# Macaron block: half feed-forward, linear attention by blocks, half feed-forward

A Trainium2 kernel in raw Bass, and a series of changes to it. Each change is traced through the code, then its result is given.

The kernel cuts the tokens into four chunks of four 128-row tiles, and each chunk passes through a half-weighted feed-forward layer, an eight-head linear attention over blocks of 32 tokens, and a second half-weighted feed-forward layer. One loop of 32 steps, one for each head of each chunk, runs the attention, and the `fill` functions insert pieces of the feed-forward work of other chunks into its steps on TensorE, ScalarE and VectorE. TensorE writes PSUM banks such as `GA`, `GB` and `GC`, which are reused many times; ScalarE and VectorE read them, GpSimd does normalization and bias work, and the sync queue moves data by DMA. Counting semaphores such as `x3_ready`, `y_sum` and `xn_lo` are the only order between engines, so every wait names a count that follows from how often the producer has been called.

## The inputs

The reference program's inputs, by name, type and shape:

~~~text
L0_attn_x: float32 [4, 512, 128]
L0_attn_w_qkv: float32 [384, 128]
L0_attn_w_out: float32 [128, 128]
L0_attn_b_out: float32 [128]
L0_attn_proj: float32 [8, 16, 128]
L0_ffn_W1: float32 [128, 512]
L0_ffn_b1: float32 [512]
L0_ffn_W2: float32 [512, 128]
L0_ffn_b2: float32 [128]
~~~

## The kernel

This version passes the check below. Parts that the changes do not touch are left out, as marked.

~~~python
from contextlib import ExitStack
import concourse.bass as bass
from concourse import mybir
F32 = mybir.dt.float32
F32R = mybir.dt.float32r
ALU = mybir.AluOpType
ACT = mybir.ActivationFunctionType
P = 128
D = 128
INTER = 512
NI = INTER // P
HEADS = 8
HD = D // HEADS
F = 128
BLOCK = 32
NB = P // BLOCK
VW = HD + 1
HALF = HEADS // 2
TERMS = 4
HI_HI, LO_HI, HI_LO, ONE = range(TERMS)
KROWS = TERMS * HD
FEAT_BUFS = 3
EPS = 1e-5
Z_EPS = 1e-8
TILES = (4, 4, 4, 4)
NC = len(TILES)
FIRST = tuple(sum(TILES[:c]) for c in range(NC))
NT = max(TILES)
END = TILES[-1]
A_SETS = ((0, 0, TILES[0] // 2), (0, TILES[0] // 2, TILES[0])) + tuple((c, 0, TILES[c]) for c in range(1, NC))
B_SETS = tuple((c, 0, TILES[c]) for c in range(NC - 1)) + ((NC - 1, 0, END // 2), (NC - 1, END // 2, END))
SETS = (A_SETS, A_SETS, B_SETS)
VECTOR_SETS = (range(0, 3), range(0, 2), range(NC - 1, NC + 1))
ALL = sum(TILES)
CHUNK = NT * P
def macaron_kernel(nc, x, w_qkv, w_out, b_out, proj, W1, b1, W2, b2, out):
    x_tiles = x.rearrange("b n d -> (b n) d").rearrange("(t p) d -> p t d", p=P)
    out_tiles = out.rearrange("b n d -> (b n) d").rearrange("(t p) d -> p t d", p=P)
    with ExitStack() as ctx:
        def sb(name, shape, dt=F32):
            return ctx.enter_context(nc.sbuf_tensor(name, shape, dt))
        def sem(name):
            return ctx.enter_context(nc.semaphore(name))
# ... lines 44 to 92 left out
        wide = [ctx.enter_context(nc.psum_tensor(f"wide{i}", [P, 2, 512], F32)) for i in range(2)]
        SO = ctx.enter_context(nc.psum_tensor("SO", [P, 512], F32))[:, :]
        GA, GB, GC = [ctx.enter_context(nc.psum_tensor(f"G{i}", [P, 512], F32))[:, :] for i in range(3)]
        S = SO[:, 0:NT * BLOCK]
        O = SO[:, P:P + HALF * NB * VW]
# ... lines 98 to 156 left out
        def wait(eng, semaphore, count):
            if count > 0:
                eng.wait_ge(semaphore, count)
        def rows(c):
            return slice(FIRST[c], FIRST[c] + TILES[c])
        def tokens(c):
            return slice(0, TILES[c] * P)
        def set_tiles(k, u):
            c, a, b = SETS[k][u]
            return c, range(a, b), slice(a * P, b * P)
        def normed_before(k, u):
            return sum(b - a for v, (_, a, b) in enumerate(SETS[k][:u]) if v in VECTOR_SETS[k])
        def normed_on_pool(k, u):
            return sum(1 for v in range(u) if v not in VECTOR_SETS[k])
        def set_of(c):
            return c + 1
        block = ctx.enter_context(nc.Block())
        @block.sync
        def _(sp):
            def move_qk(c):
                def spread_rows(source, g, term):
                    sp.dma_start(qk_packed[term::TERMS, c % 2, g * HALF:(g + 1) * HALF, tokens(c)].bitcast(F32),
                                 source[:, g, tokens(c)].bitcast(F32)).then_inc(qk_moved[g], 16)
                wait(sp, feat_sum, HEADS * (c - 1))
                for g in range(2):
                    wait(sp, qk_hi_ready, 2 * c + g + 1)
                    spread_rows(qk_hi, g, HI_HI)
                    spread_rows(qk_hi, g, HI_LO)
                    wait(sp, qk_lo_ready, 2 * c + g + 1)
                    spread_rows(qk_lo, g, LO_HI)
            def store(u):
                c, tiles, _ = set_tiles(2, u)
                wait(sp, x3_ready, u + 1)
                sp.dma_start(out_tiles[:, FIRST[c] + tiles.start:FIRST[c] + tiles.stop, :],
                             x3[:, c % 2, tiles.start:tiles.stop, :]).then_inc(stored[c % 2], 16)
            def load_x(c):
                sp.dma_start(x_in[:, rows(c), :], x_tiles[:, rows(c), :]).then_inc(x_loaded[c], 16)
            def place_proj(source, term):
                for g in range(2):
                    sp.dma_start(proj_padded[g * KROWS + term:(g + 1) * KROWS:TERMS, g, :, :].bitcast(F32),
                                 source[:, :, :].bitcast(F32)).then_inc(proj_moved, 16)
            def move_ones(slot):
                sp.dma_start(qk_packed[ONE::TERMS, slot, :, :].bitcast(F32),
                             sixteenth[:, :].rearrange("p (a n) -> p a n", a=1).broadcast_to([P // TERMS, HEADS, CHUNK])
                             ).then_inc(ones_moved[slot], 16)
# ... lines 202 to 228 left out
            for i in range(2):
                sp.wait_ge(stored[i], 16 * ((NC + 1 - i) // 2 + (1 if i == (NC - 1) % 2 else 0)))
        @block.tensor
        def _(pe):
            def turn_normed(k, u, bank):
                c, tiles, _ = set_tiles(k, u)
                for n, t in enumerate(tiles):
                    if u in VECTOR_SETS[k]:
                        wait(pe, xn_ready[k], normed_before(k, u) + n + 1)
                    elif n == 0:
                        wait(pe, xn_pool[k], normed_on_pool(k, u) + 1)
                    mm = pe.transpose(bank[:, t * P:(t + 1) * P], xn[k][:, t, :], ident[:, :])
                mm.then_inc(turned[k], 1)
            def ffn_up(f, u, i, bank):
                k, cols = 2 * f, slice(i * P, (i + 1) * P)
                _, _, part = set_tiles(k, u)
                if i == 0:
                    wait(pe, xn_lo[k], u + 1)
                pe.matmul(bank[:, part], w1_hi[:, cols], xnT_hi[k][:, part], start=True, stop=False)
                pe.matmul(bank[:, part], w1_lo[:, cols], xnT_hi[k][:, part], start=False, stop=False)
                pe.matmul(bank[:, part], w1_hi[:, cols], xnT_lo[k][:, part], start=False, stop=True).then_inc(hidden_sum[f], 1)
            def ffn_down(f, u, i, bank):
                _, tiles, _ = set_tiles(2 * f, u)
                wait(pe, hidden_ready[f], NI * u + i + 1)
                for t in tiles:
                    mm = pe.matmul(bank[:, t * D:(t + 1) * D], hidden[f][:, i, t * P:(t + 1) * P], w2[:, i, :],
                                   start=(i == 0 and t == tiles[0]), stop=(i == NI - 1 and t == tiles[-1]))
                if i == NI - 1:
                    mm.then_inc(y_sum[f], 1)
            def qk_product(u, g, bank):
                c, tiles, part = set_tiles(1, u)
                wait(pe, xn_hi[1], u + 1)
                mm = pe.matmul(bank[:, part], wqk[:, g, :], xnT1[:, part], start=True, stop=True)
                if tiles.stop == TILES[c]:
                    mm.then_inc(qk_sum, 1)
            def v_product(c, bank):
                for t in range(TILES[c]):
                    mm = pe.matmul(bank[:, t * D:(t + 1) * D], xnT1[:, t * P:(t + 1) * P], wv_out[:, 0, :],
                                   start=True, stop=True)
                mm.then_inc(v_sum, 1)
            def feature_product(n):
                c, h = divmod(n, HEADS)
                if h % HALF == 0:
                    wait(pe, qk_moved[h // HALF], 3 * 16 * (c + 1))
                for s in range(2):
                    mm = pe.matmul(wide[n % 2][:, s, tokens(c)], proj_padded[:, s, h, :],
                                   qk_packed[:, c % 2, h, tokens(c)], start=True, stop=True)
                mm.then_inc(feat_sum, 1)
            def score(n):
                c = n // HEADS
                wait(pe, feat_ready, n + 1)
                for t in range(TILES[c]):
                    for j in range(NB):
                        tok = slice(t * P + j * BLOCK, t * P + (j + 1) * BLOCK)
                        mm = pe.matmul(S[j * BLOCK:(j + 1) * BLOCK, t * BLOCK:(t + 1) * BLOCK],
                                       feat[:, n % FEAT_BUFS, 1, tok], feat[:, n % FEAT_BUFS, 0, tok],
                                       start=True, stop=True)
                mm.then_inc(scored, 1)
# ... lines 287 to 294 left out
                col = (h % HALF) * NB * VW
                for t in range(TILES[c]):
                    mm = pe.matmul(O[t * BLOCK:(t + 1) * BLOCK, col:col + NB * VW], scores_sb[:, n % 2, t, :],
                                   v_blocks[:, c % 2, t, h, :, :].rearrange("p j w -> p (j w)"),
                                   start=True, stop=True)
                mm.then_inc(mixed, 1)
            def turn_attn(c, bank):
                q = TILES[c] * BLOCK
                wait(pe, attn_ready, 2 * c + 2)
                for j in range(NB):
                    mm = pe.transpose(bank[:, j * q:(j + 1) * q],
                                      attn[0:q, j, :, :].rearrange("p h d -> p (h d)"), ident[0:q, 0:q])
                mm.then_inc(attn_turned, 1)
            def out_product(u, bank):
                c, tiles, _ = set_tiles(2, u)
                wait(pe, attnT_ready, c + 1)
                for t in tiles:
                    mm = pe.matmul(bank[:, t * D:(t + 1) * D],
                                   attnT[:, t, :, :].rearrange("p j q -> p (j q)"), wv_out[:, 1, :],
                                   start=True, stop=True)
                mm.then_inc(out_sum, 1)
            def keep_busy(times):
                for _ in range(times):
                    pe.matmul(W0B[:, 0:P], ident[:, :], ident[:, :], start=True, stop=True)
            def fill_before(c, s):
                if s == 5 and c < 2:
                    ffn_down(0, set_of(c + 2), 2, GC)
                if s == 5 and c == 2:
                    ffn_down(1, 0, 1, GC)
                if s == 5 and c == 3:
                    ffn_down(1, 1, 1, GA)
            def fill_first(c, s):
                u = set_of(c + 2)
                if s == 0 and c == 1:
                    ffn_up(0, u, 0, GA)
                if s == 1 and c == 0:
                    ffn_up(0, u, 1, GA)
                if s == 1 and c == 1:
                    wait(pe, x1_ready, u)
                    turn_attn(0, GC)
                    ffn_up(0, u, 1, GB)
                if s == 2 and c == 0:
                    wait(pe, x1_ready, u)
                    turn_normed(1, u - 1, GB)
                    wait(pe, hidden_ready[0], NI * u + 2)
                    ffn_up(0, u, 2, GA)
                if s == 2 and c == 1:
                    wait(pe, hidden_ready[0], NI * u + 2)
                    turn_normed(1, u - 1, GB)
                    out_product(0, GC)
                    ffn_up(0, u, 2, GA)
                if s == 3:
                    qk_product(u - 1, 0, GB)
                    if c == 1:
                        wait(pe, x2_ready, 1)
                    qk_product(u - 1, 1, GC)
                    wait(pe, hidden_ready[0], NI * u + 3)
                    ffn_up(0, u, 3, GA)
                if s == 4:
                    wait(pe, hidden_ready[0], NI * u + 4)
                    v_product(c + 1, GA)
                    wait(pe, qk_lo_ready, 2 * (c + 1) + 2)
                    ffn_down(0, u, 0, GC)
                    ffn_down(0, u, 1, GC)
                if s == 5:
                    ffn_down(0, u, 3, GC)
                if s == 5 and c == 0:
                    wait(pe, qk_lo_ready, 4)
                    turn_normed(0, set_of(3), GB)
                if s == 6 and c == 1:
                    turn_normed(2, 0, GB)
            def fill_third(s):
                if s == 0:
                    ffn_up(1, 0, 0, GA)
                if s == 1:
                    wait(pe, x1_ready, set_of(3) + 1)
                    turn_attn(1, GC)
                    ffn_up(1, 0, 1, GB)
                if s == 2:
                    wait(pe, hidden_ready[1], 2)
                    turn_normed(1, set_of(3), GB)
                    out_product(1, GC)
                    ffn_up(1, 0, 2, GA)
                if s == 3:
                    qk_product(set_of(3), 0, GB)
                    wait(pe, x2_ready, 2)
                    qk_product(set_of(3), 1, GC)
                    wait(pe, hidden_ready[1], 3)
                    ffn_up(1, 0, 3, GA)
                if s == 4:
                    wait(pe, hidden_ready[1], 4)
                    v_product(3, GA)
                    wait(pe, qk_lo_ready, 2 * 3 + 2)
                    ffn_down(1, 0, 0, GC)
                if s == 5:
                    turn_normed(2, 1, GB)
                    ffn_down(1, 0, 2, GC)
                if s == 6:
                    ffn_down(1, 0, 3, GC)
            def fill_fourth(s):
                if s == 0:
                    ffn_up(1, 1, 0, GA)
                if s == 1:
                    wait(pe, x3_ready, 1)
                    turn_attn(2, GC)
                    ffn_up(1, 1, 1, GB)
                if s == 2:
                    out_product(2, GC)
                    wait(pe, hidden_ready[1], NI + 1)
                    ffn_up(1, 1, 2, GA)
                if s == 3:
                    wait(pe, hidden_ready[1], NI + 2)
                    ffn_up(1, 1, 3, GB)
                if s == 4:
                    wait(pe, hidden_ready[1], NI + 3)
                    ffn_down(1, 1, 0, GA)
                if s == 6:
                    ffn_down(1, 1, 2, GA)
                    wait(pe, hidden_ready[1], NI * 2)
                    turn_normed(2, 2, GB)
                if s == 7:
                    ffn_down(1, 1, 3, GA)
                    wait(pe, x2_ready, 3)
                    ffn_up(1, 2, 0, GC)
            def fill(c, s):
                if c < 2:
                    fill_first(c, s)
                elif c == 2:
                    fill_third(s)
                else:
                    fill_fourth(s)
            pe.wait_ge(ident_set, 1)
            keep_busy(11)
            pe.wait_ge(w_loaded[W_B1], 16)
            pe.transpose(SO[:, 0:NI], b1_rows[:, :], ident[0:NI, 0:NI]).then_inc(b1_turned, 1)
            turn_normed(0, 0, GA)
            turn_normed(0, 1, GB)
            pe.wait_ge(w_loaded[W_QKV], 16)
            for s in range(3):
                pe.transpose(W1A[:, s * D:(s + 1) * D], wqkv_rows[:, s, :], ident[:, :])
            pe.wait_ge(w_loaded[W_OUT], 16)
            pe.transpose(W1A[:, 3 * D:4 * D], wout_rows[:, :], ident[:, :]).then_inc(w_turned, 1)
            pe.wait_ge(w1_lo_ready, 1)
            pe.wait_ge(b1_ready, 1)
            for i, bank in enumerate((W0A, W0B, GC, SO)):
                ffn_up(0, 0, i, bank)
            for i, bank in enumerate((W1B, GA, GB)):
                ffn_up(0, 1, i, bank)
            pe.wait_ge(hidden_ready[0], 1)
            ffn_up(0, 1, 3, W0A)
            pe.wait_ge(w_loaded[W_W2], 16)
            pe.wait_ge(hidden_ready[0], 2)
            for i in range(NI):
                ffn_down(0, 0, i, W0B)
            turn_normed(0, 2, GC)
            for i in range(NI):
                ffn_down(0, 1, i, SO)
            for i, bank in enumerate((W1B, GA, GB)):
                ffn_up(0, 2, i, bank)
            pe.wait_ge(x1_ready, 1)
            turn_normed(1, 0, W0B)
            ffn_up(0, 2, 3, W0A)
            pe.wait_ge(x1_ready, 2)
            turn_normed(1, 1, SO)
            pe.wait_ge(hidden_ready[0], NI * 2 + 3)
            ffn_down(0, 2, 0, GB)
            pe.wait_ge(wqk_ready, 2)
            pe.wait_ge(wv_ready, 1)
            for u in range(2):
                qk_product(u, 0, W1A)
                qk_product(u, 1, W1B)
            v_product(0, SO)
            for i in range(1, NI):
                ffn_down(0, 2, i, GB)
            turn_normed(0, 3, GA)
            pe.wait_ge(padding_set, 2)
            pe.wait_ge(proj_moved, 16 * 6)
            pe.wait_ge(ones_moved[0], 16)
            feature_product(0)
            pe.wait_ge(qk_lo_ready, 2)
            feature_product(1)
            ffn_up(0, 3, 0, GC)
            pe.wait_ge(v_spread, NB)
            for n in range(HEADS * NC):
                c, h = divmod(n, HEADS)
                divided = h % HALF == 1
                if not divided:
                    if n:
                        mix(n - 1)
                    score(n)
                if n + 2 < HEADS * NC:
                    if n + 2 == HEADS:
                        pe.wait_ge(ones_moved[1], 16)
                    wait(pe, feat_ready, n + 1)
                    feature_product(n + 2)
                if divided:
                    fill_before(c, h)
                    mix(n - 1)
                    score(n)
                fill(c, h)
            mix(HEADS * NC - 1)
            ffn_up(1, NC - 2, 1, GB)
            pe.wait_ge(feat_ready, HEADS * NC)
            ffn_up(1, NC - 2, 2, W0A)
            pe.wait_ge(hidden_ready[1], NI * (NC - 2) + 1)
            turn_attn(NC - 1, GC)
            ffn_up(1, NC - 2, 3, W0B)
            out_product(NC - 1, SO)
            out_product(NC, GC)
            pe.wait_ge(x3_ready, NC - 2)
            for i in range(NI):
                ffn_down(1, NC - 2, i, GA)
            turn_normed(2, NC - 1, GB)
            pe.wait_ge(x2_ready, NC)
            turn_normed(2, NC, SO)
            for i, bank in enumerate((W1A, W1B, W0A, W0B)):
                ffn_up(1, NC - 1, i, bank)
            pe.wait_ge(x2_ready, NC + 1)
            ffn_up(1, NC, 0, GC)
            ffn_up(1, NC, 1, GB)
            pe.wait_ge(hidden_ready[1], NI * (NC - 1) + 1)
            ffn_up(1, NC, 2, W1A)
            pe.wait_ge(hidden_ready[1], NI * (NC - 1) + 2)
            ffn_up(1, NC, 3, W1B)
            pe.wait_ge(xn_lo[2], NC + 1)
            for i in range(NI):
                ffn_down(1, NC - 1, i, SO)
            pe.wait_ge(x3_ready, NC - 1)
            for i in range(NI):
                ffn_down(1, NC, i, GA)
        @block.scalar
        def _(act):
            def normed_hi(k, u, bank):
                _, _, part = set_tiles(k, u)
                wait(act, turned[k], u + 1)
                nc.scalar.copy(xnT_hi[k][:, part], bank[:, part]).then_inc(xn_hi[k], 1)
            def normed_copy(u, bank):
                _, _, part = set_tiles(1, u)
                wait(act, turned[1], u + 1)
                nc.scalar.copy(xnT1[:, part], bank[:, part]).then_inc(xn_hi[1], 1)
            def relu(f, u, i, bank):
                _, _, part = set_tiles(2 * f, u)
                wait(act, hidden_sum[f], NI * u + i + 1)
                nc.scalar.activation(hidden[f][:, i, part], bank[:, part], ACT.Relu,
                                     bias=b1_cols[:, i:i + 1]).then_inc(hidden_ready[f], 1)
            def qk_hi_copy(c, g, bank):
                wait(act, qk_sum, 2 * c + g + 1)
                wait(act, qk_moved[g], 3 * 16 * c)
                nc.scalar.copy(qk_hi[:, g, tokens(c)], bank[:, tokens(c)]).then_inc(qk_hi_ready, 1)
            def v_spreading(c, bank, part):
                wait(act, v_sum, c + 1)
                wait(act, mixed, HEADS * (c - 1))
                for j in part:
                    nc.scalar.mul(v_blocks[:, c % 2, 0:TILES[c], :, j, 0:HD].rearrange("p t h d -> p (t h) d"),
                                  bank[:, tokens(c)].rearrange("p (th d) -> p th d", d=HD),
                                  own_block[:, j:j + 1]).then_inc(v_spread, 1)
            def exp(n):
                c = n // HEADS
                wait(act, feat_sum, n + 1)
                nc.scalar.activation(expo[:, n % 2, :, tokens(c)], wide[n % 2][:, :, tokens(c)], ACT.Exp,
                                     bias=minus_one[:, 0:1]).then_inc(exp_done, 1)
            def scores_copy(n):
                c = n // HEADS
                wait(act, scored, n + 1)
                nc.scalar.copy(scores_sb[:, n % 2, 0:TILES[c], :].rearrange("p t q -> p (t q)"),
                               S[:, 0:TILES[c] * BLOCK]).then_inc(scores_out, 1)
            def attn_copy(c, bank):
                wait(act, attn_turned, c + 1)
                wait(act, out_sum, c)
                nc.scalar.copy(attnT[:, 0:TILES[c], :, :].rearrange("p t j q -> p j t q"),
                               bank[:, tokens(c)].rearrange("p (j t q) -> p j t q", j=NB, q=BLOCK)).then_inc(attnT_ready, 1)
            def fill_first(c, s):
                u = set_of(c + 2)
                if s == 0 and c:
                    relu(0, u, 0, GA)
                if s == 1 and c == 0:
                    relu(0, u, 1, GA)
                if s == 1 and c == 1:
                    attn_copy(0, GC)
                    relu(0, u, 1, GB)
                if s == 2:
                    normed_copy(u - 1, GB)
                    relu(0, u, 2, GA)
                if s == 3:
                    qk_hi_copy(c + 1, 0, GB)
                    qk_hi_copy(c + 1, 1, GC)
                    relu(0, u, 3, GA)
                if s == 4:
                    v_spreading(c + 1, GA, range(0, 2))
                if s == 5:
                    v_spreading(c + 1, GA, range(2, NB))
                if s == 5 and c == 0:
                    normed_hi(0, set_of(3), GB)
                if s == 6 and c == 1:
                    normed_hi(2, 0, GB)
            def fill_third(s):
                if s == 0:
                    relu(1, 0, 0, GA)
                if s == 1:
                    attn_copy(1, GC)
                    relu(1, 0, 1, GB)
                if s == 2:
                    normed_copy(set_of(3), GB)
                    relu(1, 0, 2, GA)
                if s == 3:
                    qk_hi_copy(3, 0, GB)
                    qk_hi_copy(3, 1, GC)
                    relu(1, 0, 3, GA)
                if s == 4:
                    v_spreading(3, GA, range(0, 2))
                if s == 5:
                    v_spreading(3, GA, range(2, NB))
                if s == 5:
                    normed_hi(2, 1, GB)
            def fill_fourth(s):
                if s == 0:
                    relu(1, 1, 0, GA)
                if s == 1:
                    attn_copy(2, GC)
                    relu(1, 1, 1, GB)
                if s == 2:
                    relu(1, 1, 2, GA)
                if s == 3:
                    relu(1, 1, 3, GB)
                if s == 6:
                    normed_hi(2, 2, GB)
                if s == 7:
                    relu(1, 2, 0, GC)
            def fill(c, s):
                if c < 2:
                    fill_first(c, s)
                elif c == 2:
                    fill_third(s)
                else:
                    fill_fourth(s)
            act.dma_start(b1_rows[:, :], b1.rearrange("(i p) -> i p", p=P)).then_inc(w_loaded[W_B1], 16)
            act.dma_start(proj_small[:, :, :], proj.rearrange("h d f -> d h f")).then_inc(w_loaded[W_PROJ], 16)
            act.wait_ge(pool_set, 1)
            nc.scalar.mul(minus_one[:, :], minus_half[:, 0:1], 2.0).then_inc(minus_one_set, 1)
            act.wait_ge(masks_set, 1)
            nc.scalar.copy(v_blocks[:, :, :, :, :, HD].rearrange("p s t h j -> p (s t h) j"),
                           own_block[:, :].rearrange("p (a j) -> p a j", a=1).broadcast_to([P, 2 * NT * HEADS, NB])
                           ).then_inc(tails_set, 1)
            act.wait_ge(w_loaded[W_PROJ], 16)
            nc.scalar.copy(proj_hi[:, :, :], proj_small[:, :, :]).then_inc(proj_hi_ready, 1)
            act.wait_ge(w_loaded[W_W1], 16)
            nc.scalar.copy(w1_hi[:, :], w1[:, :]).then_inc(w1_hi_ready, 1)
            act.wait_ge(b1_turned, 1)
            nc.scalar.copy(b1_cols[:, :], SO[:, 0:NI]).then_inc(b1_ready, 1)
            normed_hi(0, 0, GA)
            normed_hi(0, 1, GB)
            act.wait_ge(b1_ready, 1)
            for i, bank in enumerate((W0A, W0B, GC, SO)):
                relu(0, 0, i, bank)
            for i, bank in enumerate((W1B, GA, GB, W0A)):
                relu(0, 1, i, bank)
            normed_hi(0, 2, GC)
            act.wait_ge(wqk_ready, 2)
            nc.scalar.copy(wv_out[:, :, :].rearrange("p s d -> p (s d)"), W1A[:, 2 * D:4 * D]).then_inc(wv_ready, 1)
            for i, bank in enumerate((W1B, GA, GB)):
                relu(0, 2, i, bank)
            normed_copy(0, W0B)
            normed_copy(1, SO)
            relu(0, 2, 3, W0A)
            qk_hi_copy(0, 0, W1A)
            qk_hi_copy(0, 1, W1B)
            v_spreading(0, SO, range(NB))
            act.wait_ge(minus_one_set, 1)
            normed_hi(0, 3, GA)
            exp(0)
            exp(1)
            relu(0, 3, 0, GC)
            for n in range(HEADS * NC):
                c, h = divmod(n, HEADS)
                if h % HALF != 1:
                    scores_copy(n)
                if n + 2 < HEADS * NC:
                    exp(n + 2)
                if h % HALF == 1:
                    scores_copy(n)
                fill(c, h)
            relu(1, NC - 2, 1, GB)
            attn_copy(NC - 1, GC)
            relu(1, NC - 2, 2, W0A)
            relu(1, NC - 2, 3, W0B)
            normed_hi(2, NC - 1, GB)
            normed_hi(2, NC, SO)
            for i, bank in enumerate((W1A, W1B, W0A, W0B)):
                relu(1, NC - 1, i, bank)
            for i, bank in enumerate((GC, GB, W1A, W1B)):
                relu(1, NC, i, bank)
        @block.vector
        def _(dve):
            def norm_stats(k, u, src):
                _, tiles, _ = set_tiles(k, u)
                n, base, part = len(tiles), 3 * u, slice(tiles.start, tiles.stop)
                wait(dve, turned[k], u - 1 if len(tiles) < NT else u)
                for t in range(n):
                    bn = nc.vector.bn_stats(stats[k][:, tiles[t], :], src[:, t, :])
                bn.then_inc(stat_part[k], 1)
                wait(dve, stat_part[k], base + 1)
                for t in tiles:
                    bn = nc.vector.bn_aggr(moments[k][:, t, :], stats[k][:, t, :])
                bn.then_inc(stat_part[k], 1)
                wait(dve, stat_part[k], base + 2)
                nc.vector.tensor_scalar(var_eps[k][:, part], moments[k][:, part, 1], EPS, None, ALU.add).then_inc(stat_part[k], 1)
            def norm_apply(k, u, src):
                _, tiles, _ = set_tiles(k, u)
                wait(dve, rstd_ready[k], u + 1)
                wait(dve, turned[k], u - 1 if len(tiles) < NT else u)
                for n, t in enumerate(tiles):
                    nc.vector.tensor_scalar(xn[k][:, t, :], src[:, n, :], moments[k][:, t, 0:1],
                                            rstd[k][:, t:t + 1], ALU.subtract, ALU.mult).then_inc(xn_ready[k], 1)
            def normed_lo(k, u, bank):
                _, _, part = set_tiles(k, u)
                wait(dve, xn_hi[k], u + 1)
                nc.vector.tensor_tensor(xnT_lo[k][:, part], bank[:, part], xnT_hi[k][:, part].bitcast(F32),
                                        ALU.subtract).then_inc(xn_lo[k], 1)
            def qk_lo_part(c, g, bank):
                wait(dve, qk_hi_ready, 2 * c + g + 1)
                wait(dve, qk_moved[g], 3 * 16 * c)
                nc.vector.tensor_tensor(qk_lo[:, g, tokens(c)], bank[:, tokens(c)], qk_hi[:, g, tokens(c)].bitcast(F32),
                                        ALU.subtract).then_inc(qk_lo_ready, 1)
            def feature(n):
                c = n // HEADS
                wait(dve, exp_done, n + 1)
                wait(dve, scored, n + 1 - FEAT_BUFS)
                nc.vector.scalar_tensor_tensor(
                    out=feat[:, n % FEAT_BUFS, :, tokens(c)], in0=expo[:, n % 2, :, tokens(c)], scalar=1.0,
                    in1=wide[n % 2][:, :, tokens(c)], op0=ALU.min, op1=ALU.max).then_inc(feat_ready, 1)
# ... lines 725 to 740 left out
            def add_half(dst, src, bank, k, u, ready):
                c, tiles, part = set_tiles(k, u)
                nc.vector.scalar_tensor_tensor(out=dst[:, tiles.start:tiles.stop, :],
                                               in0=bank[:, part].rearrange("p (t d) -> p t d", d=D), scalar=0.5,
                                               in1=src[:, FIRST[c] + tiles.start:FIRST[c] + tiles.stop, :],
                                               op0=ALU.mult, op1=ALU.add).then_inc(ready, 1)
            def ffn_a_residual(u, bank):
                c, tiles, _ = set_tiles(0, u)
                wait(dve, y_sum[0], u + 1)
                wait(dve, x_b2_ready, c + 1)
                wait(dve, x1_bout_ready, c)
                add_half(x1, x_b2, bank, 0, u, x1_ready)
                wait(dve, x1_ready, u + 1)
                norm_stats(1, u, x1[:, tiles.start:tiles.stop, :])
            def attn_residual(u, bank):
                c, tiles, part = set_tiles(2, u)
                wait(dve, out_sum, u + 1)
                wait(dve, x1_bout_ready, c + 1)
                wait(dve, x2_b2_ready, c)
                nc.vector.tensor_tensor(x2[:, tiles.start:tiles.stop, :],
                                        x1_bout[:, FIRST[c] + tiles.start:FIRST[c] + tiles.stop, :],
                                        bank[:, part].rearrange("p (t d) -> p t d", d=D),
                                        ALU.add).then_inc(x2_ready, 1)
            def attn_stats(u):
                c, tiles, _ = set_tiles(2, u)
                wait(dve, x2_ready, u + 1)
                norm_stats(2, u, x2[:, tiles.start:tiles.stop, :])
            def ffn_b_residual(u, bank):
                c, _, _ = set_tiles(2, u)
                wait(dve, y_sum[1], u + 1)
                wait(dve, x2_b2_ready, c + 1)
                wait(dve, stored[c % 2], 16 * (c // 2))
                add_half(x3[:, c % 2, :, :], x2_b2, bank, 2, u, x3_ready)
            def fill(c, s):
                u = set_of(c + 2)
                if s == 6 and c == 0:
                    normed_lo(0, set_of(3), GB)
                if s == 2 and c:
                    attn_residual(c - 1, GC)
                if s == 2 and c in (1, 2):
                    attn_stats(c - 1)
                if s == 3 and c < 3:
                    qk_lo_part(c + 1, 0, GB)
                    qk_lo_part(c + 1, 1, GC)
                if s == 3 and c == 3:
                    attn_stats(2)
                if s == 2 and c == 0:
                    wait(dve, x_loaded[3], 16)
                    norm_stats(0, set_of(3), x_in[:, rows(3), :])
                if s == 5 and c < 2:
                    ffn_a_residual(u, GC)
                if s == 6 and c == 3:
                    normed_lo(2, 2, GB)
                if s == 6 and c == 1:
                    normed_lo(2, 0, GB)
                if s == 6 and c == 2:
                    normed_lo(2, 1, GB)
                if s == 7 and c == 2:
                    ffn_b_residual(0, GC)
                if s == 7 and c == 3:
                    ffn_b_residual(1, GA)
            for g in range(2):
                nc.vector.memset(proj_padded[g * KROWS:(g + 1) * KROWS, g, :, :].bitcast(F32), 1.0).then_inc(rows_set, 1)
            dve.wait_ge(ident_set, 1)
            nc.vector.tensor_reduce(own_block[:, :], ident.rearrange("p (j q) -> p j q", j=NB),
                                    mybir.AxisListType.X, ALU.add).then_inc(masks_set, 1)
            halves = [slice(a, b) for _, a, b in A_SETS[0:2]]
            for u in range(2):
                dve.wait_ge(x_first[u], 16)
                norm_stats(0, u, x_in[:, halves[u], :])
            for u in range(2):
                norm_apply(0, u, x_in[:, halves[u], :])
            dve.wait_ge(w1_hi_ready, 1)
            nc.vector.tensor_tensor(w1_lo[:, :], w1[:, :], w1_hi[:, :].bitcast(F32), ALU.subtract).then_inc(w1_lo_ready, 1)
            normed_lo(0, 0, GA)
            normed_lo(0, 1, GB)
            dve.wait_ge(x_loaded[1], 16)
            norm_stats(0, 2, x_in[:, rows(1), :])
            dve.wait_ge(w_turned, 1)
            turned_w = W1A.rearrange("p (s c) -> p s c", c=D)
            for s in range(2):
                nc.vector.tensor_copy(wqk[:, :, s * HALF * HD:(s + 1) * HALF * HD].rearrange("p g (d h) -> p g d h", h=HALF),
                                      turned_w[:, s, :].rearrange("p (g h d) -> p g d h", g=2, h=HALF)).then_inc(wqk_ready, 1)
            dve.wait_ge(proj_hi_ready, 1)
            nc.vector.tensor_tensor(proj_lo[:, :, :], proj_small[:, :, :], proj_hi[:, :, :].bitcast(F32),
                                    ALU.subtract).then_inc(proj_lo_ready, 1)
            norm_apply(0, 2, x_in[:, rows(1), :])
            ffn_a_residual(0, W0B)
            normed_lo(0, 2, GC)
            ffn_a_residual(1, SO)
            for u in range(2):
                norm_apply(1, u, x1[:, halves[u], :])
            dve.wait_ge(x_loaded[2], 16)
            norm_stats(0, 3, x_in[:, rows(2), :])
            for g, bank in enumerate((W1A, W1B)):
                qk_lo_part(0, g, bank)
            ffn_a_residual(2, GB)
            normed_lo(0, 3, GA)
            feature(0)
            feature(1)
            for n in range(HEADS * NC):
                c, h = divmod(n, HEADS)
                if h == 0 and c:
                    divide(c - 1, 1)
                if h == HALF:
                    divide(c, 0)
                if n + 2 < HEADS * NC:
                    feature(n + 2)
                fill(c, h)
            divide(NC - 1, 1)
            attn_residual(NC - 1, SO)
            attn_stats(NC - 1)
            attn_residual(NC, GC)
            attn_stats(NC)
            ends = [slice(a, b) for _, a, b in B_SETS[NC - 1:]]
            for g in range(2):
                norm_apply(2, NC - 1 + g, x2[:, ends[g], :])
            normed_lo(2, NC - 1, GB)
            normed_lo(2, NC, SO)
            ffn_b_residual(NC - 2, GA)
            ffn_b_residual(NC - 1, SO)
            ffn_b_residual(NC, GA)
        @block.gpsimd
        def _(pool):
            def reciprocal_root(k, u):
                _, tiles, _ = set_tiles(k, u)
                n, part = len(tiles), slice(tiles.start, tiles.stop)
                wait(pool, stat_part[k], 3 * (u + 1))
                nc.gpsimd.tensor_tensor(rstd[k][:, part], var_eps[k][:, part], minus_half[:, 0:n], ALU.pow).then_inc(rstd_ready[k], 1)
            def norm_apply(k, u, src):
                reciprocal_root(k, u)
                _, tiles, _ = set_tiles(k, u)
                wait(pool, rstd_ready[k], u + 1)
                wait(pool, turned[k], u)
                done = normed_on_pool(k, u) + 1
                def by_row(column):
                    return column[:, 0:NT].rearrange("p (t a) -> p t a", a=1).broadcast_to([P, NT, D])
                nc.gpsimd.tensor_tensor(xn[k][:, :, :], src, by_row(moments[k][:, :, 0]), ALU.subtract).then_inc(xn_centred[k], 1)
                wait(pool, xn_centred[k], done)
                nc.gpsimd.tensor_tensor(xn[k][:, :, :], xn[k][:, :, :], by_row(rstd[k][:, :]), ALU.mult).then_inc(xn_pool[k], 1)
            def add_bias(dst, src, bias, c, ready):
                nc.gpsimd.tensor_tensor(dst[:, rows(c), :], src,
                                        bias[:, :].rearrange("p (a d) -> p a d", a=1).broadcast_to([P, TILES[c], D]),
                                        ALU.add).then_inc(ready, 1)
            def add_b2_to_x(c):
                if c:
                    pool.wait_ge(x_loaded[c], 16)
                else:
                    pool.wait_ge(x_first[0], 16)
                    pool.wait_ge(x_first[1], 16)
                add_bias(x_b2, x_in[:, rows(c), :], b2_half, c, x_b2_ready)
            def add_bout(c):
                wait(pool, x1_ready, c + 2)
                add_bias(x1_bout, x1[:, 0:TILES[c], :], bout_bc, c, x1_bout_ready)
            def add_b2(c):
                wait(pool, x2_ready, c + 1 if c < NC - 1 else NC + 1)
                add_bias(x2_b2, x2[:, 0:TILES[c], :], b2_half, c, x2_b2_ready)
            nc.gpsimd.memset(minus_half[:, :], -0.5).then_inc(pool_set, 1)
# ... lines 899 to 942 left out
_INS = ['L0_attn_x', 'L0_attn_w_qkv', 'L0_attn_w_out', 'L0_attn_b_out', 'L0_attn_proj',
        'L0_ffn_W1', 'L0_ffn_b1', 'L0_ffn_W2', 'L0_ffn_b2']
def kernel(**inputs):
# ... lines 946 to 951 left out
    for name in _INS:
        a = _np.ascontiguousarray(inputs[name])
        arrays[f"in_{name}_dram"] = a
        args.append(nc.dram_tensor(f"in_{name}_dram", a.shape, _mybir.dt.from_np(a.dtype), kind="ExternalInput").ap())
    shape = inputs['L0_attn_x'].shape
    args.append(nc.dram_tensor("out_0_dram", shape, _mybir.dt.from_np(_np.dtype("float32")), kind="ExternalOutput").ap())
# ... lines 958 to 961 left out
~~~

## The check

Each version is built for the chip and then run in the instruction-level simulator with its race detector on. The run must end, and the outputs must be finite and agree with the reference within bounds. A version can fail by a data race (a PSUM bank conflict among them), a semaphore race, a deadlock, NaN or inf, wrong values, a read of memory that it has not written, or a refusal by the build. The simulator fills memory that was never written with NaN and refuses most reads of bytes that still belong to an earlier tile.

## Change 1, to the kernel above

~~~diff
--- before.py
+++ after.py
@@ -604,7 +604,7 @@
                     v_spreading(3, GA, range(0, 2))
                 if s == 5:
                     v_spreading(3, GA, range(2, NB))
-                if s == 5:
+                if s == 6:
                     normed_hi(2, 1, GB)
             def fill_fourth(s):
                 if s == 0:
@@ -775,15 +775,17 @@
                 u = set_of(c + 2)
                 if s == 6 and c == 0:
                     normed_lo(0, set_of(3), GB)
+                if s == 0 and c == 3:
+                    ffn_b_residual(0, GC)
                 if s == 2 and c:
                     attn_residual(c - 1, GC)
-                if s == 2 and c in (1, 2):
-                    attn_stats(c - 1)
                 if s == 3 and c < 3:
                     qk_lo_part(c + 1, 0, GB)
                     qk_lo_part(c + 1, 1, GC)
                 if s == 3 and c == 3:
                     attn_stats(2)
+                if s == 4 and c in (1, 2):
+                    attn_stats(c - 1)
                 if s == 2 and c == 0:
                     wait(dve, x_loaded[3], 16)
                     norm_stats(0, set_of(3), x_in[:, rows(3), :])
~~~

The change issues `normed_hi(2, 1, GB)` and the `attn_stats(c - 1)` calls at later steps and adds an `ffn_b_residual(0, GC)` call at step 0 of chunk 3. Two things are to be checked: whether every `ffn_b_residual(0, GC)` read of `GC` finishes before `turn_attn(2, GC)` writes it, and whether `x3_ready` rises exactly once per set, as `store` and the PE waits count it.

The vector engine now reaches `ffn_b_residual(0, GC)` twice: under `if s == 7 and c == 2:`, which the diff keeps, and under `if s == 0 and c == 3:`. `turn_attn(2, GC)` stands behind `wait(pe, x3_ready, 1)`. The first call raises that count to 1, so the wait orders the transposes after the first read of `GC` and not after the second.

Both calls have u = 0 and both raise `x3_ready`, so five sets give six increments. `store(0)` is released at 1 and reads slot 0 of `x3` by DMA. The second call writes the same four tiles. The line meant to hold it, `wait(dve, stored[c % 2], 16 * (c // 2))`, asks for 0 when c = 0, and `wait` skips a count of 0. Nothing orders this write after the DMA's read, which is a data race.

The other two faults also need the second call. The `GC` conflict takes its read, in the same instruction, and `store(1)`, waiting for 2 with slot 1 unwritten, is released only when it completes. Neither comes ahead of the write to `x3`.

Verdict: it fails with a data race.

Result: the version failed with a data race.

~~~text
RaceCondition: Single-core race (core 0)
WRITE(x3) without proper synchronization with prior op READ(x3) that updates stored0 to 16, but this WRITE only waited on stored0 >= 0. The prior op is SDMA packets on HWDGE queue of SP (qSPDynamicHW) engines 0,1,2,3,4,5,6,7,8,9,10,11,12,13,14,15 (#43 on engine 0).
Prior Instruction I-118 :  SP DMACopy wait:S[x3_ready]>=1 out=[dt.float32@out_0_dram_set:[[128, 128], [16384, 4], [1, 128]]] in=[dt.float32@x3_set:[[1024, 128], [128, 4], [1, 128]]] queue=qSPDynamicHW mode=Copy oob_is_err=True cce_op=AluOpType.bypass single_packet=False ant_dge_precooked=True  update:S[stored0]+=16
[cut]
~~~

## Change 2, to the kernel above

~~~diff
--- before.py
+++ after.py
@@ -325,6 +325,8 @@
                     ffn_down(1, 1, 1, GA)
             def fill_first(c, s):
                 u = set_of(c + 2)
+                if s == 0 and c == 0:
+                    ffn_up(0, u, 0, GC)
                 if s == 0 and c == 1:
                     ffn_up(0, u, 0, GA)
                 if s == 1 and c == 0:
@@ -386,10 +388,10 @@
                     v_product(3, GA)
                     wait(pe, qk_lo_ready, 2 * 3 + 2)
                     ffn_down(1, 0, 0, GC)
-                if s == 5:
+                if s == 6:
+                    ffn_down(1, 0, 2, GC)
                     turn_normed(2, 1, GB)
-                    ffn_down(1, 0, 2, GC)
-                if s == 6:
+                if s == 7:
                     ffn_down(1, 0, 3, GC)
             def fill_fourth(s):
                 if s == 0:
@@ -466,14 +468,13 @@
             v_product(0, SO)
             for i in range(1, NI):
                 ffn_down(0, 2, i, GB)
-            turn_normed(0, 3, GA)
             pe.wait_ge(padding_set, 2)
             pe.wait_ge(proj_moved, 16 * 6)
             pe.wait_ge(ones_moved[0], 16)
             feature_product(0)
             pe.wait_ge(qk_lo_ready, 2)
             feature_product(1)
-            ffn_up(0, 3, 0, GC)
+            turn_normed(0, 3, GA)
             pe.wait_ge(v_spread, NB)
             for n in range(HEADS * NC):
                 c, h = divmod(n, HEADS)
@@ -565,8 +566,8 @@
                                bank[:, tokens(c)].rearrange("p (j t q) -> p j t q", j=NB, q=BLOCK)).then_inc(attnT_ready, 1)
             def fill_first(c, s):
                 u = set_of(c + 2)
-                if s == 0 and c:
-                    relu(0, u, 0, GA)
+                if s == 0:
+                    relu(0, u, 0, GA if c else GC)
                 if s == 1 and c == 0:
                     relu(0, u, 1, GA)
                 if s == 1 and c == 1:
@@ -604,7 +605,7 @@
                     v_spreading(3, GA, range(0, 2))
                 if s == 5:
                     v_spreading(3, GA, range(2, NB))
-                if s == 5:
+                if s == 6:
                     normed_hi(2, 1, GB)
             def fill_fourth(s):
                 if s == 0:
@@ -660,10 +661,9 @@
             qk_hi_copy(0, 1, W1B)
             v_spreading(0, SO, range(NB))
             act.wait_ge(minus_one_set, 1)
+            exp(0)
             normed_hi(0, 3, GA)
-            exp(0)
             exp(1)
-            relu(0, 3, 0, GC)
             for n in range(HEADS * NC):
                 c, h = divmod(n, HEADS)
                 if h % HALF != 1:
@@ -775,15 +775,17 @@
                 u = set_of(c + 2)
                 if s == 6 and c == 0:
                     normed_lo(0, set_of(3), GB)
+                if s == 0 and c == 3:
+                    ffn_b_residual(0, GC)
                 if s == 2 and c:
                     attn_residual(c - 1, GC)
-                if s == 2 and c in (1, 2):
-                    attn_stats(c - 1)
                 if s == 3 and c < 3:
                     qk_lo_part(c + 1, 0, GB)
                     qk_lo_part(c + 1, 1, GC)
                 if s == 3 and c == 3:
                     attn_stats(2)
+                if s == 4 and c in (1, 2):
+                    attn_stats(c - 1)
                 if s == 2 and c == 0:
                     wait(dve, x_loaded[3], 16)
                     norm_stats(0, set_of(3), x_in[:, rows(3), :])
@@ -793,10 +795,8 @@
                     normed_lo(2, 2, GB)
                 if s == 6 and c == 1:
                     normed_lo(2, 0, GB)
-                if s == 6 and c == 2:
+                if s == 7 and c == 2:
                     normed_lo(2, 1, GB)
-                if s == 7 and c == 2:
-                    ffn_b_residual(0, GC)
                 if s == 7 and c == 3:
                     ffn_b_residual(1, GA)
             for g in range(2):
@@ -835,8 +835,8 @@
             for g, bank in enumerate((W1A, W1B)):
                 qk_lo_part(0, g, bank)
             ffn_a_residual(2, GB)
+            feature(0)
             normed_lo(0, 3, GA)
-            feature(0)
             feature(1)
             for n in range(HEADS * NC):
                 c, h = divmod(n, HEADS)
~~~

The change moves the startup work of set 3 among the first features and delays the chunk 2 steps of `turn_normed(2, 1, GB)`, `ffn_down` and `ffn_b_residual(0, GC)`. Two things are to be checked: whether the startup waits on `turned[0]`, `xn_lo[0]` and `feat_ready` form no cycle, and whether `ffn_b_residual(0, GC)` reads the finished sum before `turn_attn(2, GC)` overwrites `GC`.

Ahead of the loop PE issues `feature_product(0)`, `feature_product(1)` and `turn_normed(0, 3, GA)`. ScalarE takes `exp(0)` at `feat_sum` 1, `normed_hi(0, 3, GA)` at `turned[0]` 4 and `exp(1)` at `feat_sum` 2. VectorE takes `feature(0)` at `exp_done` 1, `normed_lo(0, 3, GA)` at `xn_hi[0]` 4 and `feature(1)` at `exp_done` 2. Only then does PE ask for `feat_ready` 1 in `score(0)` and `xn_lo[0]` 4 in `ffn_up(0, u, 0, GC)`. Every wait points at work issued earlier, so no cycle closes. `GA` is next written at step 1, behind that `xn_lo[0]` wait.

In chunk 2 the four `ffn_down(1, 0, i, GC)` calls run at steps 4, 5, 6 and 7, and the last raises `y_sum[1]` to 1. The Trainium skill's TensorE page says that matmuls complete in program order, so 1 means a finished sum. `ffn_b_residual(0, GC)` now stands once, at step 0 of chunk 3, waits for that 1 and raises `x3_ready` to 1. `turn_attn(2, GC)` at step 1 waits for it. The preceding `feature(26)` needs `feature_product(26)`, issued one step before those transposes.

Verdict: it passes the check.

Result: the version passed the check.

## Change 3, to the kernel above

~~~diff
--- before.py
+++ after.py
@@ -604,7 +604,7 @@
                     v_spreading(3, GA, range(0, 2))
                 if s == 5:
                     v_spreading(3, GA, range(2, NB))
-                if s == 5:
+                if s == 6:
                     normed_hi(2, 1, GB)
             def fill_fourth(s):
                 if s == 0:
@@ -784,6 +784,8 @@
                     qk_lo_part(c + 1, 1, GC)
                 if s == 3 and c == 3:
                     attn_stats(2)
+                if s == 4 and c in (1, 2):
+                    attn_stats(c - 1)
                 if s == 2 and c == 0:
                     wait(dve, x_loaded[3], 16)
                     norm_stats(0, set_of(3), x_in[:, rows(3), :])
@@ -793,10 +795,8 @@
                     normed_lo(2, 2, GB)
                 if s == 6 and c == 1:
                     normed_lo(2, 0, GB)
-                if s == 6 and c == 2:
+                if s == 7 and c == 2:
                     normed_lo(2, 1, GB)
-                if s == 7 and c == 2:
-                    ffn_b_residual(0, GC)
                 if s == 7 and c == 3:
                     ffn_b_residual(1, GA)
             for g in range(2):
~~~

The change delays `normed_hi(2, 1, GB)` and `normed_lo(2, 1, GB)` by one step, adds `attn_stats(c - 1)` at step 4, and removes the `ffn_b_residual(0, GC)` call at step 7. Two things are to be checked: whether `stat_part[2]` rises by exactly three per set, as `norm_stats` and `reciprocal_root` count it, and whether `x3_ready` reaches 1 without depending on work behind `turn_attn(2, GC)`.

`norm_stats` raises `stat_part[2]` three times, and for u = 0 its inner waits ask for 1 and 2. The vector `fill` keeps `attn_stats(c - 1)` under `if s == 2 and c in (1, 2):` and gains the same call at step 4. In chunk 1 the first `attn_stats(0)` itself waits until the count is 2. The second call then rewrites `stats[2]` with four `bn_stats`, and `wait(dve, stat_part[k], base + 1)` asks for 1, which old increments already satisfy. `bn_aggr` reads `stats[2]` with no wait on the new writes. The Trainium skill's VectorE page says that the drain between instructions does not make such a read safe. This is a data race, and the two calls for set 0 bring the count to 6, the value that `reciprocal_root(2, 1)` takes for set 1.

`x3_ready` has lost its first increment. The next comes from `ffn_b_residual(1, GA)`, which waits for `y_sum[1]` of 2. That count needs `ffn_down(1, 1, 3, GA)` at step 7 of chunk 3, behind `wait(pe, x3_ready, 1)` at step 1. This circle is a deadlock, but it lies two chunks later, so the race is met first.

Verdict: it fails with a data race.

Result: the version failed with a data race.

~~~text
RaceCondition: Single-core race (core 0)
READ(stats2) without proper synchronization with prior op WRITE(stats2) which is DVE instruction #134, but this READ is only synchronized with DVE instructions through #131.
Prior Instruction I-2032 : DVE BNStats wait:S[x2_ready]>=1 out=[dt.float32@stats2_set:[[24, 128], [1, 6]]] in=[dt.float32@x2_set:[[512, 128], [1, 128]]] 
Current Instruction I-2037 : DVE BNStatsAggregate wait:S[stat_part2]>=1 out=[dt.float32@moments2_set:[[8, 128], [1, 2]]] in=[dt.float32@stats2_set:[[24, 128], [1, 6]]] 
~~~

## Change 4, on top of change 2

~~~diff
--- before.py
+++ after.py
@@ -325,8 +325,6 @@
                     ffn_down(1, 1, 1, GA)
             def fill_first(c, s):
                 u = set_of(c + 2)
-                if s == 0 and c == 0:
-                    ffn_up(0, u, 0, GC)
                 if s == 0 and c == 1:
                     ffn_up(0, u, 0, GA)
                 if s == 1 and c == 0:
@@ -468,13 +466,14 @@
             v_product(0, SO)
             for i in range(1, NI):
                 ffn_down(0, 2, i, GB)
+            turn_normed(0, 3, GA)
             pe.wait_ge(padding_set, 2)
             pe.wait_ge(proj_moved, 16 * 6)
             pe.wait_ge(ones_moved[0], 16)
             feature_product(0)
             pe.wait_ge(qk_lo_ready, 2)
             feature_product(1)
-            turn_normed(0, 3, GA)
+            ffn_up(0, 3, 0, GC)
             pe.wait_ge(v_spread, NB)
             for n in range(HEADS * NC):
                 c, h = divmod(n, HEADS)
@@ -566,8 +565,8 @@
                                bank[:, tokens(c)].rearrange("p (j t q) -> p j t q", j=NB, q=BLOCK)).then_inc(attnT_ready, 1)
             def fill_first(c, s):
                 u = set_of(c + 2)
-                if s == 0:
-                    relu(0, u, 0, GA if c else GC)
+                if s == 0 and c:
+                    relu(0, u, 0, GA)
                 if s == 1 and c == 0:
                     relu(0, u, 1, GA)
                 if s == 1 and c == 1:
@@ -661,9 +660,10 @@
             qk_hi_copy(0, 1, W1B)
             v_spreading(0, SO, range(NB))
             act.wait_ge(minus_one_set, 1)
+            normed_hi(0, 3, GA)
             exp(0)
-            normed_hi(0, 3, GA)
             exp(1)
+            relu(0, 3, 0, GC)
             for n in range(HEADS * NC):
                 c, h = divmod(n, HEADS)
                 if h % HALF != 1:
@@ -835,8 +835,8 @@
             for g, bank in enumerate((W1A, W1B)):
                 qk_lo_part(0, g, bank)
             ffn_a_residual(2, GB)
+            normed_lo(0, 3, GA)
             feature(0)
-            normed_lo(0, 3, GA)
             feature(1)
             for n in range(HEADS * NC):
                 c, h = divmod(n, HEADS)
~~~

The change returns the set 3 startup calls to their places ahead of the main loop and keeps the delayed chunk 2 steps. Two things are to be checked: whether `ffn_up(0, 3, 0, GC)` and `relu(0, 3, 0, GC)` each run once, in the order `hidden_sum[0]` counts, and whether `ffn_b_residual(0, GC)` raises `x3_ready` before `turn_attn(2, GC)` needs it, without a cycle.

In `fill_first` chunk 0 has u = 3, and its steps 1, 2 and 3 issue `ffn_up` with i = 1, 2 and 3; step 0 issues it only for `c == 1`, where u = 4. So i = 0 of set 3 is issued once, by `ffn_up(0, 3, 0, GC)` ahead of the loop. On ScalarE `if s == 0 and c:` skips chunk 0, leaving one `relu(0, 3, 0, GC)`. Sets 0 to 2 bring `hidden_sum[0]` to 12; the startup call makes 13, which this `relu` awaits, and steps 1 to 3 make 14 to 16. PE next writes `GC` at step 3, after `wait(pe, hidden_ready[0], NI * u + 2)`, that is 14, so the `relu` has read it.

`ffn_b_residual(0, GC)` stands only at step 0 of chunk 3, after `feature(26)`. That feature needs `scored` 24 and `exp_done` 27, hence `score(23)` and `feature_product(26)`. The residual needs `y_sum[1]` 1, from `ffn_down(1, 0, 3, GC)` at step 7 of chunk 2, and `x2_b2_ready` 1. PE issues all these matmuls before step 25, where `turn_attn(2, GC)` waits for `x3_ready` 1. None depends on that transpose, so the wait is met.

Verdict: it passes the check.

Result: the version passed the check.
